# A change to a kernel

A Trainium2 kernel in raw Bass for eight cores. Each change is traced through the code before it is run; then its result is given, and at the end why.

## The inputs

From the reference program:

~~~python
kernel_name = 'mk_seq_preln_d1_jaxref_1024_600205'
def setup_inputs(seed: int = 0):
    np.random.seed(seed)
    _w = jnp.asarray
    def _L0_attn_setup():
        import jax, jax.numpy as jnp
        import numpy as np
        MAX_DISTANCE = 10
        BIAS_SCALE = 0.01
        def distance_bias(seq_len, dtype):
            pos = jnp.arange(seq_len, dtype=dtype)
            d = jnp.abs(pos[None, :] - pos[:, None])
            return jnp.clip(d, 0, MAX_DISTANCE) * BIAS_SCALE
        key = jax.random.key(seed)
        k1, k2 = jax.random.split(key)
        B, S, D_IN, D_OUT = (4, 2048, 1024, 1024)
        x = jax.random.normal(k1, (B, S, D_IN), dtype=jnp.float32)
        W = jax.random.normal(k2, (D_OUT, D_IN), dtype=jnp.float32) * (1.0 / np.sqrt(D_IN))
        b = jnp.zeros((D_OUT,), dtype=jnp.float32)
        return {'x': x, 'W': W, 'b': b}
    _L0_attn_in = _L0_attn_setup()
    def _L0_ffn_setup():
        import jax, jax.numpy as jnp
        import numpy as np
        EPS = 1e-05
        @jax.custom_vjp
        def ste_quantize(w):
            scale = jnp.maximum(jnp.mean(jnp.abs(w)), EPS)
            return jnp.clip(jnp.round(w / scale), -1.0, 1.0)
        def _ste_fwd(w):
            return (ste_quantize(w), None)
        def _ste_bwd(_, g):
            return (g,)
        ste_quantize.defvjp(_ste_fwd, _ste_bwd)
        key = jax.random.key(seed)
        k1, k2 = jax.random.split(key)
        x = jax.random.normal(k1, (8, 8192, 1024), dtype=jnp.float32)
        weight = jax.random.normal(k2, (1024, 1024), dtype=jnp.float32) * 0.02
        return {'x': x, 'weight': weight}
    _L0_ffn_in = _L0_ffn_setup()
    _d = {
        "L0_attn_x": _L0_attn_in["x"],
        "L0_attn_W": _L0_attn_in["W"],
        "L0_attn_b": _L0_attn_in["b"],
        "L0_ffn_weight": _L0_ffn_in["weight"],
    }
    _x0 = _d["L0_attn_x"]
    _d["L0_attn_x"] = jax.random.normal(jax.random.fold_in(jax.random.key(seed), 1), (8, 4096, 1024), dtype=_x0.dtype)
    del _x0
    return _d
~~~

## The kernel

This version passes the check below. Parts that the changes do not touch are left out, as marked.

~~~python
import contextlib
import numpy as np
import concourse.bass as bass
import concourse.mybir as mybir
from concourse.bass_utils import run_bass_kernel_spmd
F32 = mybir.dt.float32
BF16 = mybir.dt.bfloat16
AF = mybir.ActivationFunctionType
ALU = mybir.AluOpType
AXX = mybir.AxisListType.X
P = 128
D = 1024
NH = D // P
S = 4096
NST = S // P
NCH = S // 512
EPS = 1e-5
MAXD = 10
BSCALE = 0.01
BWID = P + MAXD - 1
EPITCH = S + P
KiB = 1024
ARENA = 16512
ARENA_END = 229344
class Queue:
    def __init__(self, name, sem, chained):
        self.name = name
        self.sem = sem
        self.chained = chained
        self.n = 0
        self.ops = []
    def op(self, fn, *waits):
        self.n += 1
        self.ops.append((fn, waits, (self.sem, self.n), 1, None))
        return (self.sem, self.n)
    def dma(self, slot, fn, *waits):
        slot.v += 16
        self.ops.append((fn, waits, (slot.sem, slot.v), 16, None))
        return (slot.sem, slot.v)
    def last(self):
        return (self.sem, self.n)
    def emit(self, eng):
        seen = {}
        done = 0
        def wait(tok):
            sem, v = tok
            if v <= 0 or seen.get(sem.name, 0) >= v:
                return
            seen[sem.name] = v
            eng.wait_ge(sem, v)
        for fn, waits, post, amt, _ in self.ops:
            for tok in waits:
                if tok is not None:
                    wait(tok)
            if self.chained and amt == 1 and done:
                wait((self.sem, done))
            inst = fn(eng, wait)
            inst.then_inc(post[0], amt)
            if amt == 1:
                done = post[1]
class Slot:
    def __init__(self, sem):
        self.sem = sem
        self.v = 0
def build_nc():
    nc = bass.Bass("TRN2", target_bir_lowering=False,
                   detect_race_conditions=False)
    x_d = nc.dram_tensor("x", [S, D], F32, kind="ExternalInput").ap()
    wt_d = nc.dram_tensor("wt", [NH, P, D], F32, kind="ExternalInput").ap()
    b_d = nc.dram_tensor("b", [D], F32, kind="ExternalInput").ap()
    ft_d = nc.dram_tensor("ft", [D, D], F32, kind="ExternalInput").ap()
    out_d = nc.dram_tensor("out", [S, D], F32, kind="ExternalOutput").ap()
    wq_d = nc.dram_tensor("wqscr", [D, D], BF16, kind="Internal").ap()
    nm_d = nc.dram_tensor("nmscr", [NST, P], F32, kind="Internal").ap()
    es_d = nc.dram_tensor("escr", [S, EPITCH], F32, kind="Internal").ap()
    with contextlib.ExitStack() as ctx:
        bank = [ctx.enter_context(nc.psum_tensor(f"pb{i}", [P, 512], F32))
                for i in range(6)]
        tbank = [ctx.enter_context(nc.psum_tensor(f"pt{i}", [P, 1024], BF16))
                 for i in range(2)]
        nviews = [0]
        def at(off, cols, dt, tag):
            nviews[0] += 1
            h = nc.alloc_sbuf_tensor_at(f"{tag}_{nviews[0]}", [P, cols], dt,
                                        offset=ARENA + off)
            size = cols * (4 if dt == F32 else 2)
            assert ARENA + off + size <= ARENA_END, (tag, off, size)
            return h[:, :]
        R_FT = 0
        R_F = 64 * KiB
        R_WT = 128 * KiB
        R_CM = 144 * KiB
        R_LN = 160 * KiB
        R_ER = 176 * KiB
        R_XB = 184 * KiB
        R_PT0 = 196 * KiB
        R_MISC = 204 * KiB
        fT = at(R_FT, NH * S, BF16, "fT")
        f_sb = at(R_F, NST * D, BF16, "f")
        wst = [at(R_F + (16 + 2 * i) * 2 * KiB, NH * P, F32, f"wst{i}")
               for i in range(NH)]
        WT = at(R_WT, NH * D, BF16, "WT")
        cmax = at(R_CM, S, F32, "cmax")
# ... lines 104 to 106 left out
        NER = 4
# ... lines 108 to 138 left out
        def misc(cols, dt, tag):
            o = (mo[0] + 31) // 32 * 32
            mo[0] = o + cols * (4 if dt == F32 else 2)
            return at(o, cols, dt, tag)
# ... lines 143 to 151 left out
        def col(c, n=1):
            return st[:, c:c + n]
        BST, MV, STD, RSTD = 0, 12, 20, 24
        EPSC, ZERO, ONE2 = 32, 33, 34
        SCALE, HTH, NHTH, TOT = 36, 37, 38, 39
        RL, ABS8, ROWB, L31 = 40, 44, 52, 56
        def mksem(name):
            return ctx.enter_context(nc.semaphore(name))
        PE = Queue("tensor", mksem("pe"), False)
        DVE = Queue("vector", mksem("dve"), True)
        ACT = Queue("scalar", mksem("act"), True)
        POOL = Queue("gpsimd", mksem("pool"), True)
        SP = Queue("sync", mksem("sp"), False)
        sl_x = [Slot(mksem(f"dx{i}")) for i in range(8)]
        sl_w = [Slot(mksem(f"dw{i}")) for i in range(NH)]
        sl_wq = [Slot(mksem(f"dq{i}")) for i in range(2)]
        sl_nm = Slot(mksem("dn"))
        sl_mrow = [Slot(mksem(f"dm{i}")) for i in range(4)]
        sl_b = Slot(mksem("db"))
        sl_e = [Slot(mksem(f"de{i}")) for i in range(NER)]
        sl_ekeep = [Slot(mksem(f"df{i}")) for i in range(16)]
        sl_row = [Slot(mksem(f"dr{i}")) for i in range(3)]
        sl_col = [Slot(mksem(f"dc{i}")) for i in range(3)]
        sl_res = [Slot(mksem(f"ds{i}")) for i in range(2)]
        sl_xt = [Slot(mksem(f"dk{i}")) for i in range(2)]
        sl_ft = [Slot(mksem(f"dh{i}")) for i in range(NCH)]
        sl_p31 = [Slot(mksem(f"dz{i}")) for i in range(4)]
        sl_pt = [Slot(mksem(f"dt{i}")) for i in range(2)]
        sl_lt = Slot(mksem("dl"))
        sl_o = Slot(mksem("do"))
        sl_o2 = [Slot(mksem(f"dp{i}")) for i in range(2)]
        POOL.op(lambda e, w: e.iota(
            tmp[:, :], [[1, P]], channel_multiplier=0,
            allow_small_or_imprecise_dtypes=True))
        POOL.op(lambda e, w: e.iota(
            band[:, :], [[1, BWID]], channel_multiplier=0,
            allow_small_or_imprecise_dtypes=True))
        t_iota = POOL.op(lambda e, w: e.iota(
            col(ROWB), [[1, 1]], base=0, channel_multiplier=1,
            allow_small_or_imprecise_dtypes=True))
        t_b = POOL.dma(sl_b, lambda e, w: e.dma_start(
            b_sb[:, :], b_d.rearrange("(c p) -> p c", p=P),
            allow_slow_non_contiguous=True))
        for i in range(8):
            t_cm0 = POOL.op(lambda e, w, i=i: e.memset(
                cmax[:, i * 512:(i + 1) * 512], -3.0e38))
        DVE.op(lambda e, w: e.memset(col(EPSC), EPS))
        DVE.op(lambda e, w: e.memset(col(ZERO), 0.0))
        t_const = DVE.op(lambda e, w: e.memset(col(ONE2, 2), 1.0))
        t_idf = DVE.op(lambda e, w: e.tensor_scalar(
            idf[:, :], tmp[:, :], col(ROWB), None, ALU.is_equal), t_iota)
        t_idb = DVE.op(lambda e, w: e.tensor_copy(idb[:, :], idf[:, :]))
        def emit_band():
            DVE.op(lambda e, w: e.tensor_scalar(
                band[:, :], band[:, :], col(ROWB), -float(MAXD - 1),
                ALU.subtract, ALU.add))
            DVE.op(lambda e, w: e.tensor_scalar(
                fband2[:, :], band[:, :], -1.0, float(MAXD),
                ALU.mult, ALU.add))
            DVE.op(lambda e, w: e.tensor_scalar_add(
                band[:, :], band[:, :], float(MAXD)))
            DVE.op(lambda e, w: e.tensor_tensor(
                band[:, :], band[:, :], fband2[:, :], ALU.min))
            return DVE.op(lambda e, w: e.tensor_scalar(
                band[:, :], band[:, :], 0.0, -BSCALE, ALU.max, ALU.mult))
        fband2 = at(R_ER, BWID, F32, "band2")
        def warm(n):
            def t_warm(e, w):
                inst = None
                for _ in range(n):
                    inst = e.matmul(bank[0][:, 0:P], idf[:, :], idf[:, :],
                                    start=True, stop=True)
                return inst
            PE.op(t_warm, t_idf)
        warm(20)
        tfree = [None, None]
        tcount = [0]
        def tpack(srcs, waits, evac_q, dst, dst3, evac_waits):
            i = tcount[0] % 2
            tcount[0] += 1
            tb = tbank[i]
            def pe(e, w):
                inst = None
                for k, s_ in enumerate(srcs):
                    inst = e.transpose(tb[:, k * P:(k + 1) * P], s_, idb[:, :])
                return inst
            tp = PE.op(pe, tfree[i], t_idb, *waits)
            src = tb[:, 0:len(srcs) * P]
            if dst3:
                src = src.rearrange("p (c x) -> p c x", c=len(srcs))
            if evac_q is DVE:
                ev = DVE.op(lambda e, w: e.tensor_copy(dst, src), tp,
                            *evac_waits)
            else:
                ev = ACT.op(lambda e, w: e.copy(dst, src), tp, *evac_waits)
            tfree[i] = ev
            return tp, ev
        def tdma(slot, dst, src, *waits):
            return SP.dma(slot, lambda e, w: e.dma_start_transpose(
                dst, src), *waits)
        x_tok = {}
        apply_tok = {}
        xtr_tok = {}
        ln1T_tok = {}
        rstd_tok = {}
        fproj_pe = {}
        def xbuf(s):
            return xe[s - 4] if 4 <= s < 8 else xb[s % 4]
        def x_load(s):
            w = apply_tok.get(s - 8 if s < 12 else s - 4)
            x_tok[s] = SP.dma(
                sl_x[s if s < 8 else s % 4], lambda e, w_: e.dma_start(
                xbuf(s)[:, :], x_d[s * P:(s + 1) * P, :]), w)
        def ln_moments(src, k, *waits):
            DVE.op(lambda e, w: e.bn_stats(col(BST, 6), src[:, 0:512]),
                   *waits)
            DVE.op(lambda e, w: e.bn_stats(col(BST + 6, 6), src[:, 512:1024]))
            return DVE.op(lambda e, w: e.bn_aggr(col(MV + 2 * k, 2),
                                                 col(BST, 12)))
        def ln_rstd(k, t, n=1):
            ACT.op(lambda e, w: e.activation(
                col(STD + k, n), st[:, MV + 2 * k + 1:MV + 2 * (k + n):2],
                AF.Ln, bias=col(EPSC), scale=1.0), t, t_const)
            return ACT.op(lambda e, w: e.activation(
                col(RSTD + k, n), col(STD + k, n), AF.Exp, bias=col(ZERO),
                scale=-0.5))
        mom_tok = {}
        def ln_stats(s):
            mom_tok[s] = ln_moments(xbuf(s), s % 4, x_tok[s])
        def ln_rs(s, n=1):
            t = ln_rstd(s % 4, mom_tok[s + n - 1], n)
            for i in range(n):
                rstd_tok[s + i] = t
        def ln_apply(s):
            k = s % 4
            apply_tok[s] = DVE.op(lambda e, w: e.tensor_scalar(
                lnb[s % 2][:, :], xbuf(s)[:, :], col(MV + 2 * k),
                col(RSTD + k), ALU.subtract, ALU.mult),
                rstd_tok[s], xtr_tok.get(s - 2))
            if s < 4:
                x_load(s + 8)
            elif 8 <= s < 16:
                x_load(s + 4)
        def xtrans(s, q=None):
            k, pos = s % 2, s % 4
            dst = ln1T[s // 4 % 2].rearrange("p (c x) -> p c x", c=NH)[
                :, :, pos * P:(pos + 1) * P]
            if s >= 16:
                xtr_tok[s] = ln1T_tok[s] = tdma(
                    sl_xt[k], dst, lnb[k][:, :], apply_tok[s],
                    fproj_pe[s // 4 - 2])
                if s < NST - 4:
                    x_load(s + 4)
                return
            srcs = [lnb[k][:, j * P:(j + 1) * P] for j in range(NH)]
            xtr_tok[s], ln1T_tok[s] = tpack(
                srcs, [apply_tok[s]], q or ACT, dst, True,
                [fproj_pe.get(s // 4 - 2)])
        cast_tok = {}
        fT_tok = {}
        fbank_free = [None, None]
        def w_load(h):
            sl_w[h].tok = SP.dma(sl_w[h], lambda e, w: e.dma_start(
                wst[h][:, :], wt_d[h]))
        def w_cast(h):
            if h in (0, 2):
                cast_tok[h] = ACT.op(lambda e, w: e.copy(
                    WT[:, h * D:(h + 1) * D], wst[h][:, :]), sl_w[h].tok)
                return
            cast_tok[h] = POOL.op(lambda e, w: e.tensor_copy(
                WT[:, h * D:(h + 1) * D], wst[h][:, :]), sl_w[h].tok)
        fcount = [0]
        def fproj(c, h, u=None):
            b = fcount[0] % 2
            fcount[0] += 1
            bk = bank[4 + b]
            r0, n = (0, 512) if u is None else (256 * u, 256)
            def pe(e, w):
                inst = None
                for dc in range(NH):
                    inst = e.matmul(
                        bk[:, 0:n], WT[:, h * D + dc * P:h * D + (dc + 1) * P],
                        ln1T[c % 2][:, dc * 512 + r0:dc * 512 + r0 + n],
                        start=(dc == 0), stop=(dc == NH - 1))
                return inst
            tp = PE.op(pe, fbank_free[b], cast_tok[h],
                       *[ln1T_tok[4 * c + i]
                         for i in range(r0 // P, (r0 + n) // P)])
            fproj_pe[c] = tp
            base = h * S + c * 512 + r0
            fbank_free[b] = ACT.op(lambda e, w: e.activation(
                fT[:, base:base + n], bk[:, 0:n], AF.Identity,
                bias=b_sb[:, h:h + 1], scale=1.0), tp, t_b)
            for v in ((0, 1) if u is None else (u,)):
                fT_tok[(c, h, v)] = fbank_free[b]
        f_tok = {}
        def ftrans(c, h):
            dst = f_sb[:, 4 * c * D:4 * (c + 1) * D].rearrange(
                "p (s x) -> p s x", s=4)[:, :, h * P:(h + 1) * P]
            src = fT[:, h * S + c * 512:h * S + (c + 1) * 512]
            free = []
            for s in range(4 * c, 4 * c + 4):
                if s == 12:
                    free.append(ab_tok[NH - 1])
                if s >= 16:
                    free.append(q_tok[(s - 16) // 2])
                if s in wqb_strip:
                    free.append(wqst_tok[wqb_strip.index(s)])
            if c == NCH - 1:
                free += [pT_tok[(NST - 1, g)] for g in range(4)]
            t = tdma(sl_ft[c], dst, src, fT_tok[(c, NH - 1, 0)],
                     fT_tok[(c, NH - 1, 1)], *free)
            for s in range(4 * c, 4 * c + 4):
                f_tok[s] = t
        ecount = [0]
        ebank_free = [[]] * 4
        er_count = [0]
        er_free = [(None, None)] * NER
        store_toks = {}
        nq_of = {}
        e_last_dve = {}
        e_last_pe = [None]
        fT_free = []
        last_cm = []
        def egroup(I, q, late=None):
            hi = I - 4 * q
            lo = max(0, hi - 3)
            n = (hi - lo + 1) * P
            c0 = lo * P
            i = ecount[0] % 4
            ecount[0] += 1
            bk = bank[i]
            def pe(e, w):
                inst = None
                for h in range(NH):
                    w(fT_tok[(I // 4, h, I % 4 // 2)])
                    inst = e.matmul(
                        bk[:, 0:n], fT[:, h * S + I * P:h * S + (I + 1) * P],
                        fT[:, h * S + c0:h * S + c0 + n],
                        start=(h == 0), stop=(h == NH - 1))
                return inst
            tp = PE.op(pe, *ebank_free[i])
            e_last_pe[0] = tp
            if I >= NST - 2:
                dst = eB[NST - 1 - I][:, c0:c0 + n]
                slot = sl_ekeep[8 * (NST - 1 - I) + q]
                free = (fproj_pe[NCH - 1], None)
                r = None
            else:
                r = er_count[0] % NER
                er_count[0] += 1
                dst = ering[r][:, 0:n]
                slot = sl_e[r]
                free = er_free[r]
            if late is not None:
                late.append(lambda: egroup_out(
                    I, q, i, r, n, c0, dst, slot, free, tp))
            else:
                egroup_out(I, q, i, r, n, c0, dst, slot, free, tp)
        def egroup_out(I, q, i, r, n, c0, dst, slot, free, tp):
            bk = bank[i]
            ta = ready = ACT.op(lambda e, w: e.copy(dst, bk[:, 0:n]), tp,
                                *free)
            ebank_free[i] = [ta]
            if q == 0:
                bw = min(n, BWID)
                ready = DVE.op(lambda e, w: e.tensor_tensor(
                    dst[:, n - bw:n], dst[:, n - bw:n],
                    band[:, BWID - bw:BWID], ALU.add), ta)
            tm = DVE.op(lambda e, w: e.reduce_max(
                rm[:, I * 9 + q:I * 9 + q + 1], dst, AXX), ta)
            m = n - P if q == 0 else n
            if m:
                tm = DVE.op(lambda e, w: e.tensor_tensor(
                    cmax[:, c0:c0 + m], cmax[:, c0:c0 + m], dst[:, 0:m],
                    ALU.max), t_cm0)
            ts = POOL.dma(slot, lambda e, w: e.dma_start(
                es_d[I * P:(I + 1) * P, c0:c0 + n], dst), ready)
            store_toks.setdefault(I, []).append(ts)
            if I < NST - 2:
                er_free[r] = (ts, tm)
            nq_of[I] = q + 1
            e_last_dve[I] = tm
        def nq(I):
            return (I + 4) // 4
        tmp_free = [None]
        tmp_tok = {}
        MB, MC = bank[4], bank[5]
        negm_tok = {}
        mb_tok = {}
        mb_free = [None]
        mc_free = [None]
        def mfin_col(I, *waits):
            q = nq_of[I]
            k = q + (1 if I < NST - 1 else 0)
            if I < NST - 1:
                t = PE.op(lambda e, w: e.transpose(
                    MC[:, 0:P], cmax[:, I * P:(I + 1) * P], idf[:, :]),
                    mc_free[0], *waits)
                mc_free[0] = DVE.op(lambda e, w: e.reduce_max(
                    rm[:, I * 9 + q:I * 9 + q + 1], MC[:, 0:P], AXX), t)
            negm_tok[I] = DVE.op(lambda e, w: e.reduce_max(
                negm[:, I:I + 1], rm[:, I * 9:I * 9 + k], AXX, negate=True))
        neg_all = []
        def mfin4(g):
            q = g + 1
            bk, free = (MB, mb_free) if g in (5, 3) else (MC, mc_free)
            def pe(e, w):
                inst = None
                for i in range(4):
                    inst = e.transpose(
                        bk[:, i * P:(i + 1) * P],
                        cmax[:, (4 * g + i) * P:(4 * g + i + 1) * P],
                        idf[:, :])
                return inst
            t = PE.op(pe, free[0], last_cm[0])
            r4 = rm[:, 36 * g:36 * g + 36].rearrange("p (s q) -> p s q", s=4)
            free[0] = DVE.op(lambda e, w: e.reduce_max(
                r4[:, :, q:q + 1], bk[:, :].rearrange(
                    "p (s x) -> p s x", s=4), AXX), t)
            t = DVE.op(lambda e, w: e.reduce_max(
                negm[:, 4 * g:4 * g + 4].unsqueeze(2), r4[:, :, 0:q + 1], AXX,
                negate=True))
            for i in range(4):
                negm_tok[4 * g + i] = t
            neg_all.append(t)
        nm_tok = {}
        def mrow_store():
            t = PE.op(lambda e, w: e.transpose(
                MC[0:NST - 4, 0:P], negm[:, 0:NST - 4], idf[:, :]),
# ... lines 482 to 486 left out
        def mrow_load(g):
            nm_tok[g] = SP.dma(sl_mrow[g % 4], lambda e, w: e.dma_start(
                mrow[g % 4][:, :],
                nm_d[4 * g:4 * g + 4, :].rearrange(
                    "s x -> (s x)").partition_broadcast(P)),
                nm_tok[None], neg_all[-1], sub_tok.get(4 * (g + 4)))
        def mfin_tmp(I):
            tmp_tok[I] = DVE.op(lambda e, w: e.tensor_scalar(
                tmp[:, :], idf[:, :], 0.0, negm[:, I:I + 1], ALU.mult,
                ALU.add), tmp_free[0])
        def mfin_row(I):
            t = tmp_tok[I]
            mb_tok[I] = tmp_free[0] = PE.op(lambda e, w: e.transpose(
                MB[:, 0:P], tmp[:, :], idf[:, :]), t, mb_free[0])
# ... lines 501 to 508 left out
        def eslot(I):
            return (NST - 1 - I) % 3
        def loadE(I):
            k = eslot(I)
            if I == NST - 3:
                free = [*fT_free]
            elif I == NST - 4:
                free = [exp_tok[NST - 1], sub_tok[NST - 2]] + store_toks[
                    NST - 1]
            elif I == NST - 5:
                free = [exp_tok[I + 3], expc_tok[I + 3]] + store_toks[NST - 2]
            else:
                free = [exp_tok[I + 3], expc_tok[I + 3]]
            n = (I + 1) * P
            stored = store_toks[I] if I >= NST - 4 else []
            row_tok[I] = ACT.dma(sl_row[k], lambda e, w: e.dma_start(
                eB[k][:, 0:n], es_d[I * P:(I + 1) * P, 0:n]),
                *free, *stored)
            below = []
            if I >= NST - 5:
                for J in range(I + 1, NST):
                    below += store_toks[J]
            col_tok[I] = ACT.dma(sl_col[k], lambda e, w: e.dma_start(
                eB[k][:, n:S].rearrange("p (j x) -> p j x", x=P),
                es_d[(I + 1) * P:S, I * P:(I + 1) * P].rearrange(
                    "(j p) x -> p j x", p=P)), *free, *below)
        def sub(I):
            n = NST - 1 - I
            dst = eB[eslot(I)][:, (I + 1) * P:S]
            src = dst
            if I == NST - 2:
                src = eB[0][:, I * P:(I + 1) * P]
            dst = dst.rearrange("p (j x) -> p j x", x=P)
            src = src.rearrange("p (j x) -> p j x", x=P)
            if I >= NST - 4:
                mbv = MB[:, 0:P].unsqueeze(1).broadcast_to([P, n, P])
                t = mb_tok[I]
            else:
                mbv = mrow[I // 4 % 4][:, I % 4 * P:(I % 4 + 1) * P]
                mbv = mbv.unsqueeze(1).broadcast_to([P, n, P])
                t = nm_tok[I // 4]
            sub_tok[I] = DVE.op(lambda e, w: e.tensor_tensor(
                dst, src, mbv, ALU.add), col_tok.get(I), t)
            if I >= NST - 4:
                mb_free[0] = sub_tok[I]
        def exp_row(I):
            n = (I + 1) * P
            src = eB[eslot(I)][:, 0:n]
            exp_tok[I] = ACT.op(lambda e, w: e.activation(
                p_sb[I % 2][:, 0:n], src, AF.Exp, bias=negm[:, I:I + 1],
                scale=1.0, accum_out=lrow[:, I:I + 1]),
                negm_tok[I], row_tok.get(I), *ptr_tok.get(I + 2, []),
                *fT_free)
        def exp_row31(g):
            c = slice(g * D, (g + 1) * D)
            exp_tok[NST - 1] = exp_tok[(NST - 1, g)] = ACT.op(
                lambda e, w: e.activation(
                    p31[:, c], eB[0][:, c], AF.Exp,
                    bias=negm[:, NST - 1:NST], scale=1.0,
                    accum_out=col(L31 + g)), negm_tok[NST - 1])
# ... lines 569 to 576 left out
        def npack(I):
            return (I + 8) // 8
        def ptrans31(g):
            c = slice(g * D, (g + 1) * D)
            pT_tok[(31, g)] = tdma(
                sl_p31[g], pT[1][:, c].rearrange("p (c x) -> p c x", x=P),
                p31[:, c], exp_tok[(31, g)])
        def ndma(I):
            return 0 if I == NST - 2 else min(I + 1, 16)
        def ptrans(I):
            n = ndma(I)
            if n == 0:
                return
            t = tdma(sl_pt[I % 2], pT[I % 2][:, 0:n * P].rearrange(
                "p (c x) -> p c x", x=P), p_sb[I % 2][:, 0:n * P], exp_tok[I],
                av_pe.get(I + 2))
            ptr_tok.setdefault(I, []).append(t)
            for g in range((n + 7) // 8):
                pT_tok[(I, g)] = t
        def ppacks(I):
            return range((ndma(I) + 7) // 8, (I + 8) // 8)
        def ptrans_pe(I, g):
            j0, j1 = 8 * g, min(8 * g + 8, I + 1)
            tp, pT_tok[(I, g)] = tpack(
                [p_sb[I % 2][:, j * P:(j + 1) * P] for j in range(j0, j1)],
                [exp_tok[I]], ACT, pT[I % 2][:, j0 * P:j1 * P], False,
                [av_pe.get(I + 2)])
            ptr_tok.setdefault(I, []).append(tp)
# ... lines 605 to 608 left out
        def csum(I):
            n = NST - 1 - I
            if n == 0:
                return
            src = pT[I % 2][:, (I + 1) * P:S]
            h = n // 2
            t = None
            if n == 1:
                t = POOL.op(lambda e, w: e.tensor_copy(
                    acc[:, 0:P], src[:, 0:P]), expc_tok[I], neg_all[-1])
                h = 1
            else:
                t = POOL.op(lambda e, w, h=h: e.tensor_tensor(
                    acc[:, 0:h * P], src[:, 0:h * P], src[:, h * P:2 * h * P],
                    ALU.add), expc_tok[I], acc_free[0])
                if n % 2:
                    t = POOL.op(lambda e, w: e.tensor_tensor(
                        acc[:, 0:P], acc[:, 0:P], src[:, (n - 1) * P:n * P],
                        ALU.add))
            cur = h
            while cur > 1:
                h = cur // 2
                t = POOL.op(lambda e, w, h=h, cur=cur: e.tensor_tensor(
                    acc[:, 0:h * P], acc[:, 0:h * P],
                    acc[:, (cur - h) * P:cur * P], ALU.add))
                cur -= h
            csum_tok[I] = t
        def lmm(I):
            if I == NST - 1:
                return
            l_pe[I] = acc_free[0] = PE.op(lambda e, w: e.matmul(
                MC[:, 256:258], acc[:, 0:P], col(ONE2, 2), start=True,
                stop=True), csum_tok[I], mc_free[0])
# ... lines 642 to 654 left out
        def res_load(I):
            free = [out1_tok.get((I + 2, 1)), *fT_free]
            res_tok[I] = POOL.dma(sl_res[I % 2], lambda e, w: e.dma_start(
                xres[I % 2][:, :], x_d[I * P:(I + 1) * P, :]), *free)
        def av(I, nb, j0, j1):
# ... lines 660 to 676 left out
            if j0 == 0:
                waits = [out1_tok.get((I + 1, nb)), *ebank_free[bav[nb]]]
            av_pe[I] = PE.op(pe, *waits)
        def out1_half(I, nb):
            s0 = nb * 512
            out1_tok[(I, nb)] = DVE.op(lambda e, w: e.scalar_tensor_tensor(
                out1[I % 2][:, s0:s0 + 512], bank[bav[nb]][:, :],
                col(RL + I % 2), xres[I % 2][:, s0:s0 + 512],
                ALU.mult, ALU.add), av_pe[I], res_tok[I], rl_tok[I],
                *[t for r in er_free for t in r])
# ... lines 687 to 694 left out
        def ln2_moments(I):
            ln2_mom[I] = ln_moments(out1[I % 2], I % 2)
        def ln2_apply(I):
            k = I % 2
            ln2_rstd[I] = ln_rstd(k, ln2_mom[I])
            ln2_tok[I] = DVE.op(lambda e, w: e.tensor_scalar(
                ln2[:, :], out1[k][:, :], col(MV + 2 * k), col(RSTD + k),
                ALU.subtract, ALU.mult), ln2_rstd[I], ln2T_rd.get(I + 1))
# ... lines 703 to 713 left out
        def wq(c, nb):
            t, c = (wqTa, c) if c < 6 else (wqTb, c - 6)
            return t[:, c * D + nb * 512:c * D + (nb + 1) * 512]
# ... lines 717 to 740 left out
        def ln2_stats0(nb):
            src = out1[0][:, nb * 512:(nb + 1) * 512]
            DVE.op(lambda e, w: e.bn_stats(col(BST + 6 * nb, 6), src))
        def tail():
# ... lines 745 to 753 left out
            for nb in range(2):
                srcs = [ln2[:, j * P:(j + 1) * P]
                        for j in range(4 * nb, 4 * nb + 4)]
                _, t = tpack(srcs, [at_[nb]], DVE if nb else ACT,
                             ln2T0[:, nb * 512:(nb + 1) * 512], False, [])
                ev.append(t)
            final(1)
            for nb in range(2):
# ... lines 762 to 780 left out
        wqst_tok = {}
        def ft_load(c):
            ft_tok[c] = SP.dma(sl_w[c], lambda e, w: e.dma_start(
                wst[c][:, :], ft_d[c * P:(c + 1) * P, :]), cast_tok[c])
        def absum(c):
            ab_tok[c] = ACT.op(lambda e, w: e.activation(
                absj[:, :], wst[c][:, :], AF.Abs, bias=col(ZERO), scale=1.0,
                accum_out=col(ABS8 + c)), ft_tok[c], apply_tok[7])
        def scale_sum():
            DVE.op(lambda e, w: e.reduce_sum(col(TOT), col(ABS8, 8), AXX),
                   ab_tok[7])
            tmp_tok[None] = DVE.op(lambda e, w: e.tensor_scalar(
                tmp[:, :], idf[:, :], 0.0, col(TOT), ALU.mult, ALU.add))
        def scale_prep():
            i = ecount[0] % 4
            ecount[0] += 1
# ... lines 797 to 801 left out
            t = DVE.op(lambda e, w: e.tensor_scalar(
                col(SCALE), bk[:, 0:1], 1.0 / (D * D), EPS, ALU.mult,
                ALU.max), tp)
            ebank_free[i] = [t]
            DVE.op(lambda e, w: e.tensor_scalar_mul(
                col(HTH), col(SCALE), 0.5))
            return DVE.op(lambda e, w: e.tensor_scalar_mul(
                col(NHTH), col(SCALE), -0.5))
        def quant(c):
            dst = wqb[c]
            DVE.op(lambda e, w: e.tensor_scalar(
                dst[:, :], wst[c][:, :], col(NHTH), None, ALU.is_lt),
                ft_tok[c])
            q_tok[c] = DVE.op(lambda e, w: e.scalar_tensor_tensor(
                dst[:, :], wst[c][:, :], col(HTH), dst[:, :], ALU.is_gt,
                ALU.subtract))
            wqst_tok[c] = SP.dma(sl_w[c], lambda e, w: e.dma_start(
                wq_d[c * P:(c + 1) * P, :], dst[:, :]), q_tok[c])
        def wq_load(c):
            i = c // 6
            dst = (wqTb if i else wqTa)[:, c % 6 * D:(c % 6 + 2) * D]
            q = ACT if i else SP
            wq_tok[i] = q.dma(sl_wq[i], lambda e, w: e.dma_start(
                dst.rearrange("p (c x) -> p c x", c=2),
                wq_d[c * P:(c + 2) * P, :].rearrange(
                    "(c p) x -> p c x", p=P)),
                *(fT_free if i else [apply_tok[NST - 2]]),
                wqst_tok[c], wqst_tok[c + 1])
        for s in range(4):
            x_load(s)
        for h in range(NH):
            w_load(h)
        for s in range(4, 8):
            x_load(s)
        for h in (1, 3, 4, 5, 6, 7):
            w_cast(h)
        def ln_done(k, q=None):
            ln_apply(k)
            xtrans(k, q)
        ln_stats(0)
        ln_rs(0)
        ln_stats(1)
        ln_rs(1)
        ln_done(0)
        warm(9)
        ln_stats(2)
        ln_rs(2)
        w_cast(0)
        ln_done(1)
        warm(4)
        ln_stats(3)
        ln_rs(3)
        fproj(0, 0, 0)
        ln_done(2, DVE)
        w_cast(2)
        fproj(0, 1, 0)
        fproj(0, 2, 0)
        ln_done(3, DVE)
        for u, h in ((0, 3), (1, 0), (1, 1), (0, 4), (1, 2), (0, 5), (1, 3),
                     (0, 6), (1, 4)):
            fproj(0, h, u)
        emit_band()
        late = []
        ln_stats(4)
        ln_rs(4)
        ln_stats(5)
        fproj(0, 5, 1)
        fproj(0, 7, 0)
        ln_rs(5)
        fproj(0, 6, 1)
        ln_done(4)
        fproj(0, 7, 1)
        ln_stats(6)
        egroup(0, 0, late)
        egroup(1, 0, late)
        ln_done(5)
        ln_rs(6)
        ln_stats(7)
        egroup(2, 0, late)
        ln_rs(7)
        ln_done(6)
        egroup(3, 0, late)
        fproj(1, 0, 0)
        fproj(1, 1, 0)
        ln_done(7)
        for k in range(4):
            ln_stats(8 + k)
        todo0 = {
            0: [late[0]], 1: [late[1]], 5: [lambda: ln_rs(8, 4)],
            6: [lambda: ln_apply(8), lambda: ln_apply(9)], 7: [late[2]],
            9: [lambda: xtrans(8), lambda: xtrans(9), lambda: ln_apply(10)],
            10: [late[3]], 11: [lambda: ln_apply(11)],
            12: [lambda: xtrans(10)], 13: [lambda: xtrans(11)],
        }
        for i, (u, h) in enumerate((
                (0, 2), (0, 3), (0, 4), (0, 5), (1, 0), (0, 6), (1, 1),
                (0, 7), (1, 2), (1, 3), (1, 4), (1, 5), (1, 6), (1, 7))):
            fproj(1, h, u)
            for fn in todo0.get(i, []):
                fn()
            if i >= 6:
                ftrans(0, i - 6)
        def stage(c):
            todo = {}
            def at_slot(i, fn):
                todo.setdefault(i, []).append(fn)
            es = [(I, q) for I in range(4 * c, 4 * c + 4)
                  for q in range(nq(I))]
            if c == NCH - 1:
                es = [(I, q) for I in (31, 30, 29, 28) for q in range(nq(I))]
            items = [lambda I=I, q=q: egroup(I, q) for I, q in es]
            if c + 1 < NCH:
                step = len(items) / NH
                for h in range(NH - 1, -1, -1):
                    items.insert(int(h * step + step / 2) if c > 1
                                 else 3 + h * 5 // 8,
                                 lambda h=h: fproj(c + 1, h))
            n = len(items)
            if c + 2 < NCH:
                s0 = 4 * c + 8
                if c == 1:
                    when = [0, 1, 2, 3, 5, 6, 7, 9, 10]
                    for k, i in enumerate((8, 10, 12, 14)):
                        at_slot(i, lambda k=k: xtrans(s0 + k))
                else:
                    when = [int(n * v) for v in (
                        0, .06, .12, .18, .25, .31, .38, .45, .52)]
                for k in range(4):
                    at_slot(when[k], lambda k=k: ln_stats(s0 + k))
                    at_slot(when[5 + k], lambda k=k: ln_apply(s0 + k))
                    if c > 1:
                        at_slot(when[5 + k], lambda k=k: xtrans(s0 + k))
                at_slot(when[4], lambda: ln_rs(s0, 4))
            if c == 1:
                for k in range(3):
                    at_slot(9 + 3 * k, lambda k=k: ft_load(k))
            if c == 2:
                for k in range(3, NH):
                    at_slot(2 * k - 6, lambda k=k: ft_load(k))
                for k in range(NH):
                    at_slot(4 + 2 * k, lambda k=k: absum(k))
                at_slot(n - 1, scale_sum)
            if c == 3:
                at_slot(1, scale_prep)
            for c_, i, k in ((3, 3, 0), (3, 6, 1), (3, 13, 2), (3, 19, 3),
                             (4, 4, 4), (4, 18, 5), (5, 4, 6), (5, 20, 7)):
                if c == c_:
                    at_slot(i, lambda k=k: quant(k))
            if c < NCH - 1:
                for h in range(NH):
                    v = (.6 + .05 * h if c < 4 or h > 3 else .02 + .07 * h)
                    at_slot(int(n * v), lambda h=h: ftrans(c, h))
                if c == NCH - 2:
                    for k in range(3):
                        at_slot(int(n * (.3 + .1 * k)),
                                lambda k=k: wq_load(2 * k))
            else:
                at_slot(9, lambda: mfin_col(31))
                for g in range(4):
                    at_slot(9 + 3 * g, lambda g=g: exp_row31(g))
                    at_slot(9 + 3 * g, lambda g=g: ptrans31(g))
                at_slot(18, lambda: (mfin_col(30, e_last_dve[30]),
                                     mfin_tmp(30)))
                at_slot(22, lambda: mfin_row(30))
                at_slot(22, lambda: sub(30))
                for h in range(NH):
                    at_slot(22 + h, lambda h=h: ftrans(c, h))
            for i, item in enumerate(items):
                item()
                for fn in todo.pop(i, []):
                    fn()
            assert not todo, todo
        for c in range(1, NCH):
            stage(c)
        bav = [(ecount[0] + i) % 4 for i in range(4)]
        fT_free += [e_last_pe[0]] + [f_tok[4 * c] for c in range(NCH)]
        res_load(31)
        rl(31)
        exp_col(30)
        exp_row(30)
        ptrans(30)
        loadE(29)
        last_cm.append(e_last_dve[28])
        for I in range(NST - 1, -1, -1):
            nx, nn, pv = I - 1, I - 2, I + 1
            first = I == NST - 1
            if not first:
                if nx >= 0:
                    exp_col(nx)
                ln2_moments(pv)
            if nn == NST - 4:
                mfin_tmp(nn)
            if nx >= 0:
                res_load(nx)
            if not first and I - 3 >= 0:
                loadE(I - 3)
            marks = {}
            def at_mark(nb, pos, fn):
                marks.setdefault((nb, pos), []).append(fn)
            if nx >= 0:
                places = [(0, 8), (0, 14), (0, 20), (1, 4)]
                if first:
                    places = [(0, 28), (1, 4), (1, 12), (1, 20)]
                for i, g in enumerate(ppacks(nx)):
                    at_mark(*places[i], lambda g=g: ptrans_pe(nx, g))
            if not first:
                at_mark(0, 18, lambda: ln2_apply(pv))
                at_mark(0, 26, lambda: (lmm(I), rl(I)))
                at_mark(*((1, 8) if pv > NST - 5 else (0, 18)),
                        lambda: ln2_trans(pv))
            if I + 2 < NST:
                at_mark(0, 7, lambda: (ffn(I + 2), final(I + 2)))
            if nx >= 0:
                at_mark(0, 26, lambda: csum(nx))
            if nn >= 0:
                if first:
                    at_mark(0, 4, lambda: (mfin_col(nn, last_cm[0]),
                                           mfin_tmp(nn)))
                    at_mark(0, 6, lambda: mfin_col(nn - 1, last_cm[0]))
                    for g, pos in zip(range(6, -1, -1),
                                      (8, 12, 16, 20, 24, 32, 40)):
                        at_mark(*divmod(pos, 32), lambda g=g: mfin4(g))
                    at_mark(1, 14, mrow_store)
                    at_mark(1, 2, lambda: loadE(28))
                    at_mark(1, 22, lambda: wq_load(6))
                if nn >= NST - 4:
                    at_mark(0, 28, lambda: mfin_row(nn))
                at_mark(1, 24 if first else 2, lambda: sub(nn))
                at_mark(1, 21 if first else 14, lambda: exp_row(nn))
            for nb in range(2):
                cut = sorted({0, 32} | {p for (n_, p) in marks if n_ == nb})
                for a, b in zip(cut, cut[1:]):
                    for fn in marks.get((nb, a), []):
                        fn()
                    av(I, nb, a, b)
                out1_half(I, nb)
                if I == 0:
                    ln2_stats0(nb)
            if nn >= 0:
                ptrans(nn)
            if first:
                for g in range(6, 2, -1):
                    mrow_load(g)
            elif nn >= 16 and nn % 4 == 0 and nn < NST - 4:
                mrow_load(nn // 4 - 4)
            if I == 0:
                ffn(pv)
        tail()
        with nc.Block() as block:
            @block.tensor
            def _(eng):
                PE.emit(eng)
            @block.vector
            def _(eng):
                DVE.emit(eng)
            @block.scalar
            def _(eng):
                ACT.emit(eng)
            @block.sync
            def _(eng):
                SP.emit(eng)
                eng.wait_ge(sl_o.sem, sl_o.v)
                for sl in sl_o2:
                    eng.wait_ge(sl.sem, sl.v)
            @block.gpsimd
            def _(eng):
                POOL.emit(eng)
    return nc
_NC_CACHE = {}
def get_nc():
    if S not in _NC_CACHE:
        _NC_CACHE[S] = build_nc()
    return _NC_CACHE[S]
def kernel(L0_attn_x, L0_attn_W, L0_attn_b, L0_ffn_weight):
    x = np.ascontiguousarray(np.asarray(L0_attn_x))
    W = np.asarray(L0_attn_W)
# ... lines 1078 to 1089 left out
~~~

## The check

Each version is built for the chip and then run in the instruction-level simulator with its race detector on. The run must end, and the outputs must be finite and agree with the reference within bounds. A version can fail by a data race, a semaphore race, a deadlock, NaN or inf, wrong values, a read of memory that it has not written, or a refusal by the build. The simulator fills memory that was never written with NaN and refuses most reads of bytes that still belong to an earlier tile.

## Change 1, to the kernel above

~~~diff
--- before.py
+++ after.py
@@ -195,11 +195,13 @@
         for i in range(8):
             t_cm0 = POOL.op(lambda e, w, i=i: e.memset(
                 cmax[:, i * 512:(i + 1) * 512], -3.0e38))
-        DVE.op(lambda e, w: e.memset(col(EPSC), EPS))
+        t_eps = DVE.op(lambda e, w: e.memset(col(EPSC), EPS))
         DVE.op(lambda e, w: e.memset(col(ZERO), 0.0))
         t_const = DVE.op(lambda e, w: e.memset(col(ONE2, 2), 1.0))
         t_idf = DVE.op(lambda e, w: e.tensor_scalar(
             idf[:, :], tmp[:, :], col(ROWB), None, ALU.is_equal), t_iota)
+        ACT.op(lambda e, w: e.activation(
+            col(STD), col(EPSC), AF.Ln, bias=col(EPSC), scale=1.0), t_eps)
         t_idb = DVE.op(lambda e, w: e.tensor_copy(idb[:, :], idf[:, :]))
         def emit_band():
             DVE.op(lambda e, w: e.tensor_scalar(
@@ -277,14 +279,16 @@
                 scale=-0.5))
         mom_tok = {}
         def ln_stats(s):
-            mom_tok[s] = ln_moments(xbuf(s), s % 4, x_tok[s])
+            mom_tok[s] = ln_moments(xbuf(s), s % 4, x_tok[s],
+                                    apply_tok.get(s - 4))
         def ln_rs(s, n=1):
             t = ln_rstd(s % 4, mom_tok[s + n - 1], n)
             for i in range(n):
                 rstd_tok[s + i] = t
         def ln_apply(s):
             k = s % 4
-            apply_tok[s] = DVE.op(lambda e, w: e.tensor_scalar(
+            apply_tok[s] = POOL.op(
+                lambda e, w: e.tensor_scalar(
                 lnb[s % 2][:, :], xbuf(s)[:, :], col(MV + 2 * k),
                 col(RSTD + k), ALU.subtract, ALU.mult),
                 rstd_tok[s], xtr_tok.get(s - 2))
@@ -314,11 +318,7 @@
             sl_w[h].tok = SP.dma(sl_w[h], lambda e, w: e.dma_start(
                 wst[h][:, :], wt_d[h]))
         def w_cast(h):
-            if h in (0, 2):
-                cast_tok[h] = ACT.op(lambda e, w: e.copy(
-                    WT[:, h * D:(h + 1) * D], wst[h][:, :]), sl_w[h].tok)
-                return
-            cast_tok[h] = POOL.op(lambda e, w: e.tensor_copy(
+            cast_tok[h] = (DVE if h in (0, 1, 3, 5) else POOL).op(lambda e, w: e.tensor_copy(
                 WT[:, h * D:(h + 1) * D], wst[h][:, :]), sl_w[h].tok)
         fcount = [0]
         def fproj(c, h, u=None):
@@ -366,10 +366,10 @@
         ecount = [0]
         ebank_free = [[]] * 4
         er_count = [0]
-        er_free = [(None, None)] * NER
+        er_free = [()] * NER
         store_toks = {}
         nq_of = {}
-        e_last_dve = {}
+        e_last_cm = {}
         e_last_pe = [None]
         fT_free = []
         last_cm = []
@@ -395,7 +395,7 @@
             if I >= NST - 2:
                 dst = eB[NST - 1 - I][:, c0:c0 + n]
                 slot = sl_ekeep[8 * (NST - 1 - I) + q]
-                free = (fproj_pe[NCH - 1], None)
+                free = (fproj_pe[NCH - 1],)
                 r = None
             else:
                 r = er_count[0] % NER
@@ -420,18 +420,17 @@
                     band[:, BWID - bw:BWID], ALU.add), ta)
             tm = DVE.op(lambda e, w: e.reduce_max(
                 rm[:, I * 9 + q:I * 9 + q + 1], dst, AXX), ta)
-            m = n - P if q == 0 else n
-            if m:
-                tm = DVE.op(lambda e, w: e.tensor_tensor(
-                    cmax[:, c0:c0 + m], cmax[:, c0:c0 + m], dst[:, 0:m],
-                    ALU.max), t_cm0)
             ts = POOL.dma(slot, lambda e, w: e.dma_start(
                 es_d[I * P:(I + 1) * P, c0:c0 + n], dst), ready)
             store_toks.setdefault(I, []).append(ts)
+            m = n - P if q == 0 else n
+            if m:
+                tm = e_last_cm[I] = DVE.op(lambda e, w: e.tensor_tensor(
+                    cmax[:, c0:c0 + m], cmax[:, c0:c0 + m], dst[:, 0:m],
+                    ALU.max), t_cm0)
             if I < NST - 2:
                 er_free[r] = (ts, tm)
             nq_of[I] = q + 1
-            e_last_dve[I] = tm
         def nq(I):
             return (I + 4) // 4
         tmp_free = [None]
@@ -833,8 +832,6 @@
             w_load(h)
         for s in range(4, 8):
             x_load(s)
-        for h in (1, 3, 4, 5, 6, 7):
-            w_cast(h)
         def ln_done(k, q=None):
             ln_apply(k)
             xtrans(k, q)
@@ -843,55 +840,64 @@
         ln_stats(1)
         ln_rs(1)
         ln_done(0)
-        warm(9)
+        warm(7)
         ln_stats(2)
         ln_rs(2)
-        w_cast(0)
         ln_done(1)
         warm(4)
         ln_stats(3)
         ln_rs(3)
+        w_cast(0)
+        w_cast(1)
         fproj(0, 0, 0)
         ln_done(2, DVE)
+        fproj(0, 1, 0)
+        ln_apply(3)
         w_cast(2)
-        fproj(0, 1, 0)
+        xtrans(3, DVE)
+        w_cast(3)
         fproj(0, 2, 0)
-        ln_done(3, DVE)
-        for u, h in ((0, 3), (1, 0), (1, 1), (0, 4), (1, 2), (0, 5), (1, 3),
-                     (0, 6), (1, 4)):
-            fproj(0, h, u)
+        fproj(0, 0, 1)
+        fproj(0, 1, 1)
+        w_cast(4)
+        w_cast(5)
+        w_cast(6)
+        w_cast(7)
+        fproj(0, 2, 1)
+        for h in (3, 4, 5, 6, 7):
+            fproj(0, h)
         emit_band()
         late = []
         ln_stats(4)
         ln_rs(4)
+        ln_apply(4)
         ln_stats(5)
-        fproj(0, 5, 1)
-        fproj(0, 7, 0)
         ln_rs(5)
-        fproj(0, 6, 1)
-        ln_done(4)
-        fproj(0, 7, 1)
+        ln_apply(5)
         ln_stats(6)
         egroup(0, 0, late)
         egroup(1, 0, late)
-        ln_done(5)
+        xtrans(4)
         ln_rs(6)
+        ln_apply(6)
         ln_stats(7)
         egroup(2, 0, late)
+        xtrans(5)
         ln_rs(7)
-        ln_done(6)
+        ln_apply(7)
         egroup(3, 0, late)
         fproj(1, 0, 0)
+        xtrans(6)
         fproj(1, 1, 0)
-        ln_done(7)
+        xtrans(7)
         for k in range(4):
             ln_stats(8 + k)
         todo0 = {
-            0: [late[0]], 1: [late[1]], 5: [lambda: ln_rs(8, 4)],
-            6: [lambda: ln_apply(8), lambda: ln_apply(9)], 7: [late[2]],
-            9: [lambda: xtrans(8), lambda: xtrans(9), lambda: ln_apply(10)],
-            10: [late[3]], 11: [lambda: ln_apply(11)],
-            12: [lambda: xtrans(10)], 13: [lambda: xtrans(11)],
+            0: [late[0]], 1: [late[1]], 4: [lambda: ln_rs(8, 4)],
+            5: [lambda: ln_apply(8), lambda: ln_apply(9)], 6: [late[2]],
+            7: [lambda: xtrans(8), lambda: ln_apply(10)],
+            8: [lambda: xtrans(9), lambda: ln_apply(11)], 9: [late[3]],
+            11: [lambda: xtrans(10)], 12: [lambda: xtrans(11)],
         }
         for i, (u, h) in enumerate((
                 (0, 2), (0, 3), (0, 4), (0, 5), (1, 0), (0, 6), (1, 1),
@@ -920,37 +926,42 @@
             if c + 2 < NCH:
                 s0 = 4 * c + 8
                 if c == 1:
-                    when = [0, 1, 2, 3, 5, 6, 7, 9, 10]
+                    when = [0, 1, 2, 3, 5, 6, 7, 9, 11]
                     for k, i in enumerate((8, 10, 12, 14)):
                         at_slot(i, lambda k=k: xtrans(s0 + k))
                 else:
                     when = [int(n * v) for v in (
-                        0, .06, .12, .18, .25, .31, .38, .45, .52)]
+                        0, .06, .12, .18, .3, .34, .41, .48, .55)]
                 for k in range(4):
                     at_slot(when[k], lambda k=k: ln_stats(s0 + k))
+                at_slot(when[4], lambda: ln_rs(s0, 4))
+                for k in range(4):
                     at_slot(when[5 + k], lambda k=k: ln_apply(s0 + k))
                     if c > 1:
                         at_slot(when[5 + k], lambda k=k: xtrans(s0 + k))
-                at_slot(when[4], lambda: ln_rs(s0, 4))
-            if c == 1:
-                for k in range(3):
-                    at_slot(9 + 3 * k, lambda k=k: ft_load(k))
-            if c == 2:
-                for k in range(3, NH):
-                    at_slot(2 * k - 6, lambda k=k: ft_load(k))
-                for k in range(NH):
-                    at_slot(4 + 2 * k, lambda k=k: absum(k))
-                at_slot(n - 1, scale_sum)
+            for c_, i, fn, k in (
+                    (1, 9, ft_load, 0), (1, 12, ft_load, 1),
+                    (1, 15, ft_load, 2), (2, 0, ft_load, 3),
+                    (2, 4, ft_load, 4), (2, 8, ft_load, 5),
+                    (2, 12, ft_load, 6), (2, 16, ft_load, 7),
+                    (2, 4, absum, 0), (2, 8, absum, 1), (2, 12, absum, 2),
+                    (2, 16, absum, 3), (3, 1, absum, 4), (3, 4, absum, 5),
+                    (3, 10, absum, 6), (3, 12, absum, 7),
+                    (3, 17, quant, 0), (3, 20, quant, 1), (4, 5, quant, 2),
+                    (4, 9, quant, 3), (4, 19, quant, 4), (4, 23, quant, 5),
+                    (5, 20, quant, 6), (5, 25, quant, 7)):
+                if c == c_:
+                    at_slot(i, lambda fn=fn, k=k: fn(k))
             if c == 3:
-                at_slot(1, scale_prep)
-            for c_, i, k in ((3, 3, 0), (3, 6, 1), (3, 13, 2), (3, 19, 3),
-                             (4, 4, 4), (4, 18, 5), (5, 4, 6), (5, 20, 7)):
-                if c == c_:
-                    at_slot(i, lambda k=k: quant(k))
+                at_slot(13, scale_sum)
+                at_slot(15, scale_prep)
+            fts = [(k, h) for k in {3: (1,), 4: (2,), 5: (3, 4),
+                                    6: (5, 6)}.get(c, ())
+                   for h in range(NH)]
+            for i, (k, h) in enumerate(fts):
+                at_slot(int(n * (i + .7) / len(fts)),
+                        lambda k=k, h=h: ftrans(k, h))
             if c < NCH - 1:
-                for h in range(NH):
-                    v = (.6 + .05 * h if c < 4 or h > 3 else .02 + .07 * h)
-                    at_slot(int(n * v), lambda h=h: ftrans(c, h))
                 if c == NCH - 2:
                     for k in range(3):
                         at_slot(int(n * (.3 + .1 * k)),
@@ -960,7 +971,7 @@
                 for g in range(4):
                     at_slot(9 + 3 * g, lambda g=g: exp_row31(g))
                     at_slot(9 + 3 * g, lambda g=g: ptrans31(g))
-                at_slot(18, lambda: (mfin_col(30, e_last_dve[30]),
+                at_slot(18, lambda: (mfin_col(30, e_last_cm[31]),
                                      mfin_tmp(30)))
                 at_slot(22, lambda: mfin_row(30))
                 at_slot(22, lambda: sub(30))
@@ -981,7 +992,7 @@
         exp_row(30)
         ptrans(30)
         loadE(29)
-        last_cm.append(e_last_dve[28])
+        last_cm.append(e_last_cm[28])
         for I in range(NST - 1, -1, -1):
             nx, nn, pv = I - 1, I - 2, I + 1
             first = I == NST - 1
@@ -1015,13 +1026,13 @@
                 at_mark(0, 26, lambda: csum(nx))
             if nn >= 0:
                 if first:
-                    at_mark(0, 4, lambda: (mfin_col(nn, last_cm[0]),
-                                           mfin_tmp(nn)))
-                    at_mark(0, 6, lambda: mfin_col(nn - 1, last_cm[0]))
+                    at_mark(0, 10, lambda: (mfin_col(nn, last_cm[0]),
+                                            mfin_tmp(nn)))
+                    at_mark(0, 14, lambda: mfin_col(nn - 1, last_cm[0]))
                     for g, pos in zip(range(6, -1, -1),
-                                      (8, 12, 16, 20, 24, 32, 40)):
+                                      (16, 19, 22, 25, 31, 36, 41)):
                         at_mark(*divmod(pos, 32), lambda g=g: mfin4(g))
-                    at_mark(1, 14, mrow_store)
+                    at_mark(1, 16, mrow_store)
                     at_mark(1, 2, lambda: loadE(28))
                     at_mark(1, 22, lambda: wq_load(6))
                 if nn >= NST - 4:
~~~

### Trace

1. Hunks in order.
 - Constants: adds token `t_eps` and an ACT Ln, `col(EPSC)` -> `col(STD)`.
 - `ln_stats` also waits `apply_tok.get(s - 4)`; `ln_apply` moves from DVE to POOL (lnb, xbuf, MV, RSTD).
 - `w_cast`: DVE for h 0, 1, 3, 5, POOL for the rest.
 - `er_free` starts as `()`; `e_last_dve` becomes `e_last_cm`, set only by the cmax update; the es_d store is traced earlier.
 - Prologue order changes for casts, `fproj(0,…)`, `xtrans` and `todo0`.
 - `stage`: new slots for rs, apply, ft_load, absum, scale, quant and ftrans.
 - `mfin_col(30)` waits `e_last_cm[31]`; the `first` marks move.

2. Ln warm-up. `t_eps` is the first DVE op (value 1), so EPSC is written. The input is 2e-5, so the logarithm is finite. The next writer of `col(STD)` is `ln_rstd` on the same chained ACT queue. Ordered.

3. Does POOL read MV or RSTD after they are overwritten? MV+2k is rewritten by `bn_aggr` of s+4, behind a `bn_stats` that waits `apply_tok[s]`. `.get` could silently return None, so trips are tested. s=4 finds 0. s=8..11 find 4..7, traced earlier. s=12 in stage 1 finds 8 from `todo0`. s=28 in stage 5 finds 24 from stage 4. RSTD is rewritten by `ln_rs(8,4)`, waiting `mom_tok[11]`, which follows the wait on `apply_tok[7]`; POOL is chained, so 4..6 are finished too. ACT's read of the variance precedes apply through `rstd_tok`.

4. Is lnb free when POOL writes it? This needs `xtr_tok[s-2]` to exist at trace time. apply 4 and 5 find 2 and 3. The printed order is xtrans(4), apply 6, xtrans(5), apply 7. apply 8 and 9 at i=5 find 6 and 7. At i=7 xtrans(8) precedes apply 10; at i=8 xtrans(9) precedes apply 11. Stage 1: apply at 6, 7, 9, 11 and xtrans at 8, 10, 12, 14, so apply 14 finds 12 and apply 15 finds 13. Stage 2, n=20: `when` = 0,1,2,3,6,6,8,9,11; rs and the first apply share slot 6, and rs is registered first. Every trip has its token.

5. Legality of the moved op: SBUF operands and [P,1] scalars, no PSUM, so the Trainium skill's GpSimd limit is not touched. Its "GPSIMD Engine Reference" warns that consecutive Pool instructions do not order the eight cores. `POOL` is built with chained True, and `emit` waits on the previous value.

6. Buffers once protected by DVE order. `x_load` waits `apply_tok`, and apply follows the moments. `wq_load` waits `apply_tok[30]`; chaining covers 28 and 29. `exp_row31` waits only `negm_tok[31]`: that DVE value follows ACT copies, PE egroups, fT(7), fproj(7) and `ln1T_tok[28..31]`, whose DMAs waited on the applies. absum still waits `apply_tok[7]`. ftrans(0) starts at i=6, behind `x_load(12)` on SP, whose wait on apply 8 implies 4..7.

7. Casts and fproj(0). Casts 0 and 1 precede fproj(0,0,0); cast 2 precedes fproj(0,2,0); 4..7 precede h 3..7. Halves u=1 are traced after xtrans(3). Halves 0 and 1 exist for h 0..2, and `u=None` sets both for 3..7. egroup(0) finds every key. fband2 shares bytes with R_ER, but late[0] on ACT follows `ln_rs(4)`, whose moments come after emit_band on DVE.

8. egroup. `*()` and `(fproj_pe[NCH-1],)` unpack properly, and `out1_half` iterates either. For m=0, tm remains the reduce_max, so er_free holds the last DVE reader. The store still waits `ready`.

9. `mfin_col(30, e_last_cm[31])`: who writes cmax columns of block 30? I=31, q=0: lo=28, m=384, blocks 28..30. I=30, q=0 covers 27..29. Only row 31 matters, and its q=7 update is later on chained DVE. Row 30's rm entries come from items 8..15, before slot 18. Bank 5's last ACT evacuation precedes the stage 7 copies. `e_last_cm[28]` exists: q=7 has n=128, m=128.

10. Stage slots. n is 16, 20, 24, 28, 32, 36. The largest fixed slots are 15, 16, 20, 23, 25 and, in stage 7, 29 of 32, and ftrans tops out at 23 of 24, 31 of 32, 35 of 36, so `assert not todo` holds. In stage 3, absum(7) at 12, scale_sum at 13, scale_prep at 15 and quant(0) at 17 are in dependency order. ftrans(3) in stage 5 finds `ab_tok[7]`; ftrans(4) finds q 0 and 1; ftrans(5) and (6) in stage 6 find q 2..5; ftrans(7) finds 6 and 7.

11. Can a late quant overwrite f already transposed? wqb offsets are left out. The former order had ftrans(4,0) at stage 4 slot 0 before quant(4), and ftrans(5,0) at stage 5 slot 0 before quant(6). A strip used by wqb[4] or [5] would therefore be at least 20, and by [6] or [7] at least 24. Those are now transposed in stage 6, behind every quant. wqb[2] and [3] move to stage 4, where only ftrans(2), strips 8..11, runs; that chunk formerly ran in stage 2, before any quant, so no wqb lives there.

12. Marks. mfin4 now sits at 16, 19, 22, 25, 31, 36, 41. `csum(30)` at 26 takes `neg_all[-1]`, formerly g=2, now g=3. Does acc overlap cmax columns that g=2 reads, bytes 4096..6143? acc's offset is left out. Its widest trip is 15 blocks, 7680 bytes at fp32. mrow needs 8 KiB and is loaded only after all groups. Formerly g=1 and g=0 were also still unread, which excludes the first 4 KiB for acc's first block. An acc in the upper 8 KiB would be untouched; the printed lines show no conflict but do not fully settle it.

13. Banks in the marks: MB goes g=5 at 19, g=3 at 25, mfin_row(29) at 28, sub at (1,24), each behind `mb_free`. MC users chain on `mc_free`. mrow_store at (1,16) follows g=0 at (1,9); its body is left out.

14. Hang: every token is traced before use and each queue keeps trace order, so no cycle forms.

15. The riskiest new access is POOL's read of MV/RSTD beside DVE's next moments, closed by `apply_tok.get(s - 4)`. The residual doubt is acc against the mfin4(2) read. The forecast is a pass; a failure would most likely be a data race there.

Verdict before the run: it passes the check (chance of passing: 80 in 100).

### Result

The version passed the check. It also gave the right result on a Trainium2 chip.

## Why change 1 passed

A near version failed with a data race:

~~~text
RaceCondition: Single-core race (core 0)
READ(st_70_112) without proper synchronization with prior op WRITE(st_70_112) which is DVE instruction #43, but this READ is only synchronized with DVE instructions through #31.
Prior Instruction I-5397 : DVE BNStatsAggregate out=[dt.float32@st_70_112_set+12:[[64, 128], [1, 2]]] in=[dt.float32@st_70_112_set:[[64, 128], [1, 12]]]  update:S[dve]++1
Current Instruction I-7556 : ACT Activation out=[dt.float32@st_70_112_set+20:[[64, 128], [1, 1]]] in=[dt.float32@st_70_112_set+13:[[64, 128], [2, 1]], dt.float32@st_70_112_set+32:[[64, 128], [1, 1]], 1, 0] func=ActivationFunctionType.Ln  update:S[act]++1
~~~

From that version to this one:

~~~diff
--- before.py
+++ after.py
@@ -280,5 +280,6 @@
         mom_tok = {}
         def ln_stats(s):
-            mom_tok[s] = ln_moments(xbuf(s), s % 4, x_tok[s])
+            mom_tok[s] = ln_moments(xbuf(s), s % 4, x_tok[s],
+                                    apply_tok.get(s - 4))
         def ln_rs(s, n=1):
             t = ln_rstd(s % 4, mom_tok[s + n - 1], n)
@@ -926,6 +927,6 @@
                 s0 = 4 * c + 8
                 if c == 1:
-                    when = [0, 1, 2, 3, 5, 6, 7, 8, 10]
-                    for k, i in enumerate((9, 10, 12, 13)):
+                    when = [0, 1, 2, 3, 5, 6, 7, 9, 11]
+                    for k, i in enumerate((8, 10, 12, 14)):
                         at_slot(i, lambda k=k: xtrans(s0 + k))
                 else:
~~~

The weak point is the reuse of `col(MV + 2 * k, 2)` every fourth strip. DVE writes it in `bn_aggr`; ACT reads the variance in `ln_rstd`; after the change POOL, no longer DVE, reads the mean. In the kernel before the change `ln_apply` was itself a DVE op waiting `rstd_tok[s]`, so chained DVE order held back the next moments.

Now `mom_tok[s] = ln_moments(xbuf(s), s % 4, x_tok[s],` with `apply_tok.get(s - 4))` does that. `apply_tok[4]` follows `rstd_tok[4]`, which follows the Ln, so one wait covers both readers.

The near version lacks it. Counting DVE ops, #31 is the `bn_aggr` of strip 4 and #43 that of strip 8, both at st+12. The ACT Ln, input st+13, one column, is `ln_rs(4)`: it waited for #31, and nothing kept #43 behind it. `x_tok[8]` implies only `apply_tok[0]`. The rule comes from the code (`chained` orders one queue only) and from the Trainium skill's overview, where engines synchronise only through semaphores.

The second hunk closes another gap, not run by itself: with apply 14 at slot 8 and `xtrans(12)` at slot 9, `xtr_tok.get(s - 2)` returned None, leaving `lnb[0]` unguarded. Slots 9 and 8 supply the token.

The trace in hindsight. The forecast was right. Step 3 decided it: it ties `bn_stats` to `apply_tok[s]` and says that ACT's variance read precedes apply through `rstd_tok`, which is the pair in the near version's message. Step 4 found the `lnb` tokens by slot.

One slip: step 11, "Those are now transposed in stage 6": strips 28 to 31, if used, are chunk 7, transposed in stage 7. Every quant ends by stage 5, so the conclusion stands.

Steps 11 and 12 rested on left-out offsets, step 13 partly on the left-out `mrow_store`. The passing check settles step 12's doubt about `acc` against the columns of g=2 as far as the race detector sees, and the possible race of step 15 with it.

To carry over. When an op moves from a chained queue to another engine, list each small buffer that it or its producers read, and check that the next writer on the old queue waits for the moved op. Also check that each `.get` token has been traced by then.
